# A change to a kernel

A Trainium2 kernel in raw Bass. Each change is traced through the code before it is run; then its result is given, and at the end why.

## The inputs

From the reference program:

~~~python
kernel_name = 'mk_gnn_ffn_d1_gnn_r8_df4d04'
~~~

The reference program's inputs, by name, type and shape:

~~~text
x: float32 [12500, 256]
src: int32 [200000]
dst: int32 [200000]
L0_gnn_W1: float32 [256, 256]
L0_gnn_b1: float32 [256]
L0_gnn_W2: float32 [256, 256]
L0_gnn_b2: float32 [256]
L0_gnn_W3: float32 [256, 256]
L0_gnn_b3: float32 [256]
L0_ffn_W_gat: float32 [256, 16]
L0_ffn_att_src: float32 [4, 4]
L0_ffn_att_dst: float32 [4, 4]
L0_ffn_b_gat: float32 [16]
L0_ffn_ln_gamma: float32 [16]
L0_ffn_ln_beta: float32 [16]
L0_ffn_W1: float32 [4, 256, 512]
L0_ffn_b1: float32 [4, 512]
L0_ffn_W2: float32 [4, 512, 256]
L0_ffn_b2: float32 [4, 256]
L0_ffn_edge_index: int32 [2, 131072]
~~~

## The kernel

This version passes the check below. Parts that the changes do not touch are left out, as marked.

~~~python
from contextlib import ExitStack
import concourse.bass as bass
from concourse import mybir
ALU = mybir.AluOpType
ACT = mybir.ActivationFunctionType
F32 = mybir.dt.float32
BF16 = mybir.dt.bfloat16
I32 = mybir.dt.int32
AX = mybir.AxisListType
P = 128
U = 16
SRC_BITS = 14
# ... lines 13 to 21 left out
        self.eng, self.sem, self.n = eng, sem, 0
# ... lines 23 to 26 left out
def build(nc, x, src, dst, gnn_w, gnn_b, w_gat, att_src, att_dst, b_gat, ln_gamma, ln_beta,
          ew1, eb1, ew2, eb2, edges2, out):
    N, D = x.shape
    NB = -(-N // P)
    TAIL = N - (NB - 1) * P
    KD = D // P
    NE, _, HID = ew1.shape
# ... lines 34 to 44 left out
    PAIRS = NB // 2
    assert 4 * LAPS * U + sum(LAST) == C1 and max(LAST) <= U and len(LAST) <= 4 and 0 < REST1 <= C1
# ... lines 47 to 52 left out
    key_dram = nc.dram_tensor("sorted_keys", (P * 2048,), I32).ap()
# ... lines 54 to 56 left out
    y_dram = nc.dram_tensor("expert_rows", (NB * P, NE, D), F32).ap()
    dst_dram = nc.dram_tensor("sorted_targets", (E1P // SEARCH, SEARCH), I32).ap()
    with ExitStack() as ctx:
# ... lines 60 to 62 left out
        def sem(name):
            s = nc.alloc_semaphore(name=name)
            phase_sems.append(s)
            return s
# ... lines 67 to 80 left out
        ones = sb("ones", [P, P])
        zeros = sb("zeros", [P, P])
        part = sb("partition_number", [P, 1])
        idx = [sb("idx1", [P, C1], I32), sb("idx2", [P, COLS2], I32)]
        keep1 = sb("keep_within_node", [P, C1])
        carry_from = sb("carry_from_partition", [P, P])
        fix_at = sb("row_of_leading_run", [P, 1], I32)
        take1 = sb("last_edge_of_gnn_node", [P, NB], I32)
        staged = sb("staged_indices", [P, 4, U], I32)
        unsorted_i = sb("unsorted_flag", [P, 1], I32)
        dinv = sb("dinv", [P, NB])
# ... lines 92 to 104 left out
        put_at = sb("first_edge_of_node", [P, NB], I32)
        take_at = sb("last_edge_of_node", [P, NB], I32)
        lonely = sb("node_without_edges", [P, NB])
        lead = sb("leading_run", [P, 4], I32)
# ... lines 109 to 112 left out
        gates = sb("gates", [P, NB, NE])
# ... lines 114 to 140 left out
        def make_hots(dve, rows, halves, lo16, hi16, s_made, s_free):
            lo, hi = hot_tiles(rows)
            dve.sem_inc(s_free, 2)
            with dve.Fori(0, halves // 2) as g:
                for a in range(2):
                    dve.wait_ge(s_free, g * 2 + (a + 1))
                    at = bass.ds(g * (2 * U) + a * U, U)
                    nc.vector.tensor_tensor(lo[a], iota_rep[0:rows],
                                            lo16[0:rows, at].unsqueeze(1).broadcast_to([rows, P, U]), ALU.is_equal)
                    nc.vector.tensor_tensor(hi[a], iota_rep[0:rows, 0:NB],
                                            hi16[0:rows, at].unsqueeze(1).broadcast_to([rows, NB, U]),
# ... lines 152 to 175 left out
        def partition_bits(link, pi, bits_i, bits, flips):
            link(nc.vector.tensor_copy(pi, part[:]))
# ... lines 178 to 184 left out
        def sort_keys(dve, link, keys, C, upper, bits, flips, t, s_turn, s_back, first=0):
# ... lines 186 to 188 left out
            for k in range(1, depth + 1):
                if k < depth:
                    lo = 2 if k == 1 else 1 << (k - 1)
                    hi = 4 if k == 1 else 3 << (k - 1)
                    mid = a.rearrange("p (g w) -> p g w", w=2 << k)[:, :, lo:hi]
                    link(nc.vector.tensor_scalar(mid, mid, -1.0, None, ALU.mult))
# ... lines 195 to 218 left out
        def sorted_in(keys, C):
            depth = C.bit_length() - 1
            return keys[sum(range(1, depth + 1)) + sum(j + 1 + depth for j in range(7)) & 1]
        def turn_keys(pe, keys, C, s_turn, s_back, first=0):
            depth = C.bit_length() - 1
            a, b = keys
            if sum(range(1, depth + 1)) % 2:
# ... lines 226 to 237 left out
        def exchange_parted(low, high, d, to, d_next):
            for t, op in enumerate((ALU.min, ALU.max)):
# ... lines 240 to 257 left out
        def sort_keys_parted(dve, link, whole, parts, turned_ps, C, low, bits, flips, t, s_turn, s_back):
# ... lines 259 to 261 left out
            def step(halves, d, d_next):
# ... lines 263 to 267 left out
            for k in range(1, depth + 1):
                d = 1 << (k - 1)
                if k == 1:
                    mid = whole.rearrange("p (g w) -> p g w", w=4)[:, :, 2:4]
                    link(nc.vector.tensor_scalar(mid, mid, -1.0, None, ALU.mult))
                elif k < depth:
                    for side in range(2):
                        mid = here[side].rearrange("p (g t r) -> p g t r", t=2, r=d)[:, :, 1 - side]
                        ins = nc.vector.tensor_scalar(mid, mid, -1.0, None, ALU.mult)
# ... lines 277 to 283 left out
                for j in range(k - 1, -1, -1):
                    d_next = 1 << (j - 1) if j else None if k == depth else 1 << k
                    step(parted_halves(whole, 1) if k == 1 else compact(1 << j), 1 << j, d_next)
                    yield
            for k in range(7):
                link(nc.vector.tensor_scalar(whole, whole, flips[:, k:k + 1], None, ALU.mult))
                for top in (k, depth - 1):
# ... lines 291 to 294 left out
                    for j in range(top, -1, -1):
                        d_next = 1 << (j - 1) if j else None
                        if j == top:
# ... lines 298 to 300 left out
                            step((low_here, higher), 1 << j, d_next)
                        else:
                            step(compact(1 << j), 1 << j, d_next)
# ... lines 304 to 310 left out
        class SecondGraph:
            def __init__(self):
                C = COLS2
                at = [P * U // 2, 0]
                def area(n, dt=F32, of=0):
                    home = (work[:], HG[:].rearrange("p b f -> p (b f)"))[of]
                    a = home[:, at[of]:at[of] + n]
                    at[of] += n
                    assert at[of] <= (2 * U * D, NB * GW)[of]
                    return a.bitcast(dt) if dt != F32 else a
                self.dst_i, self.src_i, self.tmp_i = area(C, I32), area(C, I32), area(C, I32)
# ... lines 322 to 327 left out
                self.column_at = at[1]
                self.column = area(C, F32, 1)
                self.pi, self.bits_i = area(1, I32), area(8, I32)
# ... lines 331 to 334 left out
                self.dump_at = at[0] - 2 * NB
# ... lines 336 to 342 left out
            def on_sync(self, sp):
                sp.dma_start(self.dst_i, edges2[1].rearrange("(p c) -> p c", p=P)).then_inc(self.s_in, 16)
                sp.dma_start(self.src_i, edges2[0].rearrange("(p c) -> p c", p=P)).then_inc(self.s_in, 16)
                sp.dma_start(first_dram[0:E2].rearrange("(p a b) f -> p a (b f)", p=P, a=32),
                             zeros[:].unsqueeze(1).broadcast_to([P, 32, P])).then_inc(self.s_z, 16)
                sp.dma_start(run_dram[E2:E2 + P], zeros[:, 0:RW]).then_inc(self.s_z, 16)
            def on_tensor(self, pe):
# ... lines 350 to 356 left out
                nc.tensor.matmul(ps[:, 6, 0:NB], ones[:], self.cnt, start=True, stop=True)
                nc.tensor.matmul(ps[:, 6, NB:2 * NB], lower[:], self.cnt, start=True, stop=True).then_inc(self.s_pre, 1)
            def on_vector(self, dve):
# ... lines 360 to 382 left out
                link(nc.vector.tensor_scalar(self.keys.bitcast(I32), src_i, KEY_BASE, None, ALU.bitwise_or))
# ... lines 384 to 388 left out
                for h in range(C // U):
                    yield
                    dve.wait_ge(self.s_used, h + 1)
                    at = slice(h * U, (h + 1) * U)
                    nc.vector.tensor_tensor(lo[h % 2], iota_ps.unsqueeze(2).broadcast_to([P, P, U]),
                                            lo16[:, at].unsqueeze(1).broadcast_to([P, P, U]), ALU.is_equal)
                    yield
                    nc.vector.tensor_tensor(hi[h % 2], iota_ps[:, 0:NB].unsqueeze(2).broadcast_to([P, NB, U]),
                                            hi16[:, at].unsqueeze(1).broadcast_to([P, NB, U]),
# ... lines 398 to 404 left out
                ki = self.keys.bitcast(I32)
# ... lines 406 to 430 left out
                nc.vector.tensor_scalar(tt0, firstf, -1.0, float(C - 1), ALU.add, ALU.min)
# ... lines 432 to 445 left out
                link(nc.vector.scalar_tensor_tensor(tt0, part[:], float(C), tt0, ALU.mult, ALU.add))
                nc.vector.tensor_copy(lead[:, 1:2], tt0)
                link(nc.vector.tensor_scalar(tt1, part[:], float(E2), None, ALU.add))
# ... lines 449 to 474 left out
        PER = NB // CHUNKS
        assert PER * CHUNKS == NB
        def moments(link, ready, sl=slice(0, NB)):
            st, m = stats[:, sl], mv[:, sl]
# ... lines 479 to 485 left out
        def order_and_normalise(src_ap, dst_ap):
            at = [P * U // 2]
            def area(n, dt=F32):
                a = work[:, at[0]:at[0] + n]
                at[0] += n
# ... lines 491 to 497 left out
            dst_i, tmp_i, column = area(C, I32), area(C, I32), area(C)
            rises = dst_f = tmp_i.bitcast(F32)
            keep = keep1[:]
            follow_i = area(1, I32)
            pi, bits_i = area(1, I32), area(8, I32)
# ... lines 503 to 508 left out
            assert at[0] <= second.dump_at
# ... lines 510 to 516 left out
            block_at = free[:, o:o + NB].bitcast(I32)
# ... lines 518 to 525 left out
            number = free[:, o:o + NB].bitcast(I32)
            assert o + NB <= NB * GW
            found = spare[:, 0:NB * SEARCH].bitcast(I32).rearrange("p (b s) -> p b s", s=SEARCH)
# ... lines 529 to 539 left out
            s_found = [ctx.enter_context(nc.semaphore(f"blocks_in{c}")) for c in range(CHUNKS)]
# ... lines 541 to 546 left out
            with nc.Block() as block:
# ... lines 548 to 563 left out
                def _(pool):
# ... lines 565 to 567 left out
                    nc.gpsimd.memset(ones[:], 1.0)
# ... lines 569 to 576 left out
                    nc.gpsimd.iota(part[:], pattern=[[0, 1]], base=0, channel_multiplier=1,
# ... lines 578 to 588 left out
                def _(dve):
# ... lines 590 to 595 left out
                    nc.vector.tensor_copy(iota_rep, iota[:].unsqueeze(2).broadcast_to([P, P, U]))
# ... lines 597 to 612 left out
                def _(pe):
                    pe.wait_ge(s_c, 1)
                    pe.wait_ge(s_all, 1)
                    nc.tensor.matmul(ps[:, 0, 0:1], ones[:], breaks, start=True, stop=True).then_inc(s_brk, 1)
# ... lines 617 to 620 left out
            with nc.Block() as block:
                @block.sync
                def _(sp):
                    def run():
                        sp.wait_ge(s_sorted, 1)
                        sp.dma_start(key_dram.rearrange("(p c) -> p c", p=P), sorted_in(keys, CK).bitcast(I32)).then_inc(s_kept, 16)
# ... lines 627 to 630 left out
                def _(dve):
                    def run():
# ... lines 633 to 636 left out
                        nc.vector.memset(keys[0].bitcast(I32)[:, C:CK], KEY_BASE | (1 << 2 * SRC_BITS) - 1)
                        link(nc.vector.tensor_scalar(keys[0].bitcast(I32)[:, 0:C], dst_i, KEY_BASE, None, ALU.bitwise_or))
# ... lines 639 to 652 left out
            with nc.Block() as block:
                @block.sync
                def _(sp):
# ... lines 656 to 658 left out
                    for j in range(2):
                        sp.dma_start(sums_dram[E1P + j * P:E1P + (j + 1) * P].rearrange("p (a f) -> p a f", f=P),
                                     zeros[:].unsqueeze(1).broadcast_to([P, D // P, P])).then_inc(s_z, 16)
                    for i in range(3):
                        sp.dma_start(gw_sb[:, i], gnn_w[i].rearrange("(k p) n -> p k n", p=P)).then_inc(s_w, 16)
                        sp.dma_start(gb_sb[:, i], gnn_b[i].rearrange("(a n) -> a n", a=1).broadcast_to([P, D])).then_inc(s_w, 16)
                    sp.dma_start(wg_sb[:, :, 0:HE], w_gat.rearrange("(k p) n -> p k n", p=P)).then_inc(s_w, 16)
                    for i, v in enumerate((att_src.rearrange("h e -> (h e)"), att_dst.rearrange("h e -> (h e)"),
                                           b_gat, ln_gamma, ln_beta)):
                        sp.dma_start(row16[:, i], v.rearrange("(a n) -> a n", a=1).broadcast_to([P, HE])).then_inc(s_w, 16)
                    sp.dma_start(eb1_sb[:].rearrange("p (e k) -> p e k", e=NE), eb1.rearrange("e (k p) -> p e k", p=P), allow_slow_non_contiguous=True).then_inc(s_w, 16)
                    for c in range(CHUNKS):
                        end = (c + 1) * PER
                        for s, mine in zip(s_t0, (by_dve, by_act)):
                            sp.wait_ge(s, sum(b < end for b in mine))
                        at = slice(c * PER * P, (c + 1) * PER * P)
                        sp.dma_start(table[at].rearrange("(b p) f -> p b f", p=P),
# ... lines 676 to 680 left out
                def _(pool):
                    pool.wait_ge(s_put, 16)
                    pool.wait_ge(s_blk, 1)
                    for c in range(CHUNKS):
                        for b in range(bounds[c], bounds[c + 1]):
                            nc.gpsimd.indirect_dma_start(
                                out=found[:, b], out_offset=None, in_=dst_dram,
                                in_offset=bass.IndirectOffsetOnAxis(ap=block_at[:, b:b + 1], axis=0)).then_inc(s_found[c], 16)
                @block.vector
                def _(dve):
                    link = Chain(dve, s_d3)
                    sampled = dst_i.rearrange("p (j s) -> p j s", s=SEARCH)[:, :, 0]
                    nc.vector.memset(lo16[:, SAMPLES:PADDED], float(NO_DST))
                    nc.vector.memset(hi16[:, SAMPLES:PADDED], float(NO_DST))
                    nc.vector.memset(blocks[:, NB:NB + 1], float(E1P // SEARCH))
# ... lines 696 to 714 left out
                    for c in range(CHUNKS):
                        sl, new = tiles_of(c), slice(bounds[c], bounds[c + 1])
# ... lines 717 to 721 left out
                        moments(link, s_ag, sl)
                        dve.wait_ge(s_found[c], 16 * n)
                        link(nc.vector.tensor_tensor(less[:, 0:n], found[:, new], number[:, new].unsqueeze(2).broadcast_to([P, n, SEARCH]),
                                                     ALU.is_lt))
# ... lines 726 to 728 left out
                        link(nc.vector.reciprocal(rstd[:, sl], rstd[:, sl]))
                        dve.wait_ge(s_innn, c + 1)
                        link(nc.vector.tensor_tensor(t[:, sl], ps[:, 7, P + c * PER:P + (c + 1) * PER], inside[:, sl], ALU.subtract))
                        link(nc.vector.scalar_tensor_tensor(cnt[:, sl], apart[:, sl], float(SEARCH), t[:, sl], ALU.mult, ALU.add))
                        dve.sem_inc(s_cc, 1)
                        dve.wait_ge(s_sq, c + 1)
                        link(nc.vector.reciprocal(dinv[:, sl], dinv[:, sl]))
                        link(nc.vector.tensor_tensor(rstd[:, sl], rstd[:, sl], dinv[:, sl], ALU.mult))
                        link(nc.vector.scalar_tensor_tensor(shift[:, sl], mv[:, sl, 0], -1.0, rstd[:, sl], ALU.mult, ALU.mult))
# ... lines 738 to 742 left out
                    nc.vector.tensor_copy(heads, dst_f[:, 0:1].broadcast_to([P, P]))
# ... lines 744 to 753 left out
                    nc.vector.tensor_scalar(tt0, firstf, -1.0, float(C - 1), ALU.add, ALU.min)
# ... lines 755 to 765 left out
                    link(nc.vector.scalar_tensor_tensor(tt0, part[:], float(C), tt0, ALU.mult, ALU.add))
                    link(nc.vector.tensor_scalar(tt1, part[:], float(E1P + P), None, ALU.add))
# ... lines 768 to 771 left out
                    link(nc.vector.scalar_tensor_tensor(begin, blocks[:, 0:NB], float(SEARCH), inside[:, 0:NB], ALU.mult, ALU.add))
                    link(nc.vector.tensor_scalar(has, cnt, 1.0, None, ALU.min))
                    link(nc.vector.tensor_tensor(t, begin, cnt, ALU.add))
                    link(nc.vector.tensor_scalar(t, t, -float(E1P + 1), None, ALU.add))
                    link(nc.vector.tensor_tensor(t, t, has, ALU.mult))
                    link(nc.vector.tensor_scalar(t, t, float(E1P), None, ALU.add))
                    link(nc.vector.tensor_copy(take1[:], t))
                @block.tensor
                def _(pe):
                    count_hots(pe, P, HALVES, ps[:, 5, 0:NB], s_hot, s_free, s_cnt)
                    pe.wait_ge(s_cc, 1)
                    nc.tensor.matmul(ps[:, 6, 0:NB], ones[:], cnt, start=True, stop=True)
# ... lines 784 to 798 left out
                def _(act):
                    act.dma_start(dst_dram.rearrange("(p j) s -> p (j s)", p=P), dst_i).then_inc(s_put, 16)
                    for c in range(CHUNKS):
                        sl = tiles_of(c)
                        act.wait_ge(s_ag, c + 1)
                        nc.scalar.activation(rstd[:, sl], mv[:, sl, 1], ACT.Sqrt, bias=eps[:, 0:1]).then_inc(s_sqr, 1)
                        act.wait_ge(s_cc, c + 2)
                        nc.scalar.activation(dinv[:, sl], cnt[:, sl], ACT.Sqrt, bias=ones[:, 0:1]).then_inc(s_sq, 1)
# ... lines 807 to 826 left out
        folded = gates[:].rearrange("p b e -> p (b e)")[:, 0:2 * KD * HE].rearrange("p (w k e) -> p w k e", w=2, k=KD)
# ... lines 828 to 838 left out
        s_sums = [ctx.enter_context(nc.semaphore(f"node_sums_in{r}")) for r in range(4)]
        s_fixout = ctx.enter_context(nc.semaphore("gnn_fix_rows_out"))
        def layer(l, s_stored=None):
# ... lines 842 to 866 left out
            tails = [(4 * LAPS + j, j, LAPS, size, 4 * LAPS * U + sum(LAST[:j])) for j, size in enumerate(LAST)]
            groups = lambda size: -(-size // 4)
            copies = 4 * 4 * LAPS + sum(groups(size) for size in LAST)
            row_base = [l * 16 * (U * LAPS + sum(t[3] for t in tails if t[1] == r)) for r in range(4)]
# ... lines 871 to 873 left out
            def on_scalar(act):
                act.sem_inc(s_free, FREE)
                def put(m, r):
                    nc.scalar.copy(staged[:, r], idx[0][:, bass.ds(m * U, U)]).then_inc(s_stg, 1)
# ... lines 878 to 935 left out
                def keep(n, r):
                    act.wait_ge(s_u, n + 5)
                    for a in range(2):
                        b = n * 2 + a
                        ins = nc.scalar.activation(acc[:, bass.ds(b * D, D)], ust[:, r, a], ACT.Copy,
                                                   scale=dinv[:, bass.ds(b, 1)])
                    ins.then_inc(s_a, 1)
                skewed(act, PAIRS, (0, turned), (4, activate), (5, keep), period=4)
            def on_gpsimd(pool):
# ... lines 945 to 947 left out
                def gather(m, r):
# ... lines 949 to 952 left out
                    for k in range(U):
                        nc.gpsimd.indirect_dma_start(
                            out=rows_in[r][:, k], out_offset=None, in_=table,
                            in_offset=bass.IndirectOffsetOnAxis(ap=staged[:, r, k:k + 1], axis=0),
# ... lines 957 to 960 left out
                for m, r, uses, size, c in tails:
                    pool.wait_ge(s_c, m * U + (U + 1))
                    for k in range(size):
                        nc.gpsimd.indirect_dma_start(
                            out=rows_in[r][:, k], out_offset=None, in_=table,
                            in_offset=bass.IndirectOffsetOnAxis(ap=idx[0][:, c + k:c + k + 1], axis=0),
# ... lines 967 to 970 left out
                nc.gpsimd.indirect_dma_start(
                    out=sums_dram, out_offset=bass.IndirectOffsetOnAxis(ap=fix_at[:, 0:1], axis=0),
                    in_=run_fixed, in_offset=None, compute_op=ALU.add).then_inc(s_fixout, 16)
                pool.wait_ge(s_fixout, 16 * (l + 1))
                for n in range(PAIRS):
                    if n >= 4:
                        pool.wait_ge(s_sums[n % 4], node_base[n % 4] + 32 * (n // 4))
                    for b in (2 * n, 2 * n + 1):
                        nc.gpsimd.indirect_dma_start(
                            out=acc[:, b * D:(b + 1) * D], out_offset=None, in_=sums_dram,
                            in_offset=bass.IndirectOffsetOnAxis(ap=take1[:, b:b + 1], axis=0)).then_inc(s_sums[n % 4], 16)
                if last:
                    for n in range(PAIRS):
                        pool.wait_ge(s_hc, n + 3)
                        for b in (2 * n, 2 * n + 1):
                            nc.gpsimd.indirect_dma_start(
                                out=first_dram, out_offset=bass.IndirectOffsetOnAxis(ap=put_at[:, b:b + 1], axis=0),
                                in_=HG[:, b, CH:GW], in_offset=None).then_inc(s_put, 16)
# ... lines 989 to 1052 left out
            def on_vector(dve):
                if last:
                    link = Chain(dve, s_lk)
                    for w in range(2):
                        link(nc.vector.tensor_tensor(folded[:, w], wg_sb[:, :, 0:HE],
                                                     row16[:, w].unsqueeze(1).broadcast_to([P, KD, HE]), ALU.mult))
# ... lines 1059 to 1084 left out
                if last:
# ... lines 1086 to 1095 left out
                    def bias(n):
# ... lines 1097 to 1099 left out
                        for a in range(2):
                            ins = nc.vector.scalar_tensor_tensor(ust[:, n % 4, a], ps[:, 2 + n % 2, a * D:(a + 1) * D],
                                                                 dinv[:, n * 2 + a:n * 2 + a + 1], gb_sb[:, l],
# ... lines 1103 to 1135 left out
                def add(n, r):
# ... lines 1137 to 1139 left out
                    nc.vector.tensor_tensor(flat2(zst[:, r]), acc[:, bass.ds(n * 2 * D, 2 * D)], flat2(selfs[:, r]),
                                            ALU.add).then_inc(s_z, 1)
                def bias(n, r):
                    dve.wait_ge(s_y, n + 5)
                    dve.wait_ge(s_a, n + 1)
                    for a in range(2):
                        ins = nc.vector.scalar_tensor_tensor(ust[:, r, a], ps[:, 4 + r, a * D:(a + 1) * D],
                                                             dinv[:, bass.ds(n * 2 + a, 1)], gb_sb[:, l],
# ... lines 1148 to 1151 left out
            def on_sync(sp):
# ... lines 1153 to 1156 left out
                def out_chunk(slot, size, c, done):
                    hold(sp, s_free, done)
                    sp.dma_start(sums_rows[:, bass.ds(c, size)], sums_out[slot][:, 0:size]).then_inc(s_out[slot], 16)
# ... lines 1160 to 1199 left out
                def own(n, r):
                    if not (isinstance(n, int) and n < 4):
                        hold(sp, s_z, n - 3)
                    sp.dma_start(selfs[:, r], table[bass.ds(n * 2 * P, 2 * P)].rearrange("(a p) f -> p a f", p=P)).then_inc(s_self[r], 16)
                def store(n, r):
                    hold(sp, s_a, n + 5)
                    sp.dma_start(table[bass.ds(n * 2 * P, 2 * P)].rearrange("(a p) f -> p a f", p=P),
                                 acc[:, bass.ds(n * 2 * D, 2 * D)].rearrange("p (a f) -> p a f", a=2)).then_inc(s_o, 16)
# ... lines 1208 to 1213 left out
        after = layer(1, first[5])
# ... lines 1215 to 1247 left out
        starts = [sum(PARTS[:i]) for i in range(NC)]
        assert sum(PARTS) == COLS2
        turns = [(NC + 1 - r) // 2 for r in range(2)]
        at = [0]
        def area(*shape):
# ... lines 1253 to 1255 left out
            a = acc[:, at[0]:at[0] + n]
            at[0] += n
# ... lines 1258 to 1264 left out
        at[0] += NH * CC
        pw = ps[:, 6:8].rearrange("p w (h c) -> p w h c", h=NH)
        xs = area(HE, CC)
        scanned = at[0]
        run = area(2, CC, RW)
        y0 = at[0]
        yst = area(4, 2, D)
        tails = area(3, CH)
        ends_m, ends_s = area(P + 1), area(P + 1)
        ends_e, ends_x, ends_t = area(2, P), area(P), area(P)
        fix, fixed = stats_flat[:, 0:RW], stats_flat[:, RW:2 * RW]
        fix_m, fix_e = area(NH), area(2, NH)
        fix_t = area(2, CH)
        x1t = area(2, 2, D)
# ... lines 1279 to 1288 stand in the diff
        o = SLOTS * 2 * D
        ring_y = [acc[:, o + j * slot:o + (j + 1) * slot] for j in range(2)]
        ring_y += [work[:, j * slot:(j + 1) * slot] for j in range(4)]
        free = onehot[:].rearrange("p a u m -> p (a u m)")
        ring_y += [free[:, j * slot:(j + 1) * slot] for j in range(2)]
        ring_y.append(acc[:, y0:y0 + slot])
        ring_y = [v.rearrange("p (a e f) -> p a e f", a=2, e=NE) for v in ring_y]
        o += 2 * slot
        small = acc[:, o:o + 2 * NB * HE].rearrange("p (a b e) -> p a b e", a=2, b=NB)
        o += 2 * NB * HE
        diags = [gw_sb[:].rearrange("p l k n -> p (l k n)")[:, 0:2 * NE * P], acc[:, o:o + 2 * NE * P]]
        diags = [v.rearrange("p (a e n) -> p a e n", a=2, e=NE) for v in diags]
        o += 2 * NE * P
# ... lines 1302 to 1307 stand in the diff
        node_rows = acc[:, scanned:scanned + NB * RW].rearrange("p (b f) -> p b f", f=RW)
        o = scanned + NB * RW
        sums = acc[:, o:o + NB * CH].rearrange("p (b f) -> p b f", f=CH)
        o += NB * CH
        u16 = acc[:, o:o + NB * HE].rearrange("p (b e) -> p b e", b=NB)
        assert o + NB * HE <= y0
        first_rows = run.rearrange("p a b c -> p (a b c)")[:, 0:COLS2 * NH].rearrange("p (c f) -> p c f", f=NH)
        first_lead = fix
        o = NE * KH * D + NE * D
        xt = work[:, o:o + 2 * 2 * D].rearrange("p (r a k n) -> p r a k n", r=2, a=2, k=KD)
        o += 2 * 2 * D
        hid = work[:, o:o + 2 * KH * 2 * P].rearrange("p (r k n) -> p r k n", r=2, k=KH)
        assert o + 2 * KH * 2 * P <= 2 * U * D
        s_lead = sem("lead_rows_in")
        PART = CC // 4
        s_rows = [[sem(f"edge_rows_in{r}_{j}") for j in range(4)] for r in range(2)]
        rows_due = lambda i, j: 16 * sum(max(0, min(PART, PARTS[k] - j * PART)) for k in range(i % 2, i + 1, 2))
        s_took, s_first, s_ade = sem("edge_rows_used"), sem("first_scores_in"), sem("target_scores_spread")
        s_sc, s_exp, s_run = sem("scores"), sem("exps"), sem("chunk_done")
        s_out = [sem(f"chunk_out{r}") for r in range(2)]
        s_top, s_fixrow, s_fixput = sem("tops_copied"), sem("fix_rows_in"), sem("fix_rows_out")
        s_node = [sem(f"node_rows_in{q}") for q in range(len(SPANS))]
# ... lines 1330 to 1335 stand in the diff
        s_gates, s_diag, s_mix = sem("gates_ready"), sem("diagonals_made"), sem("pair_mixed")
        s_tail, s_tailt, s_ende, s_endt, s_fixd, s_fixe, s_fixo = (sem(c) for c in (
            "tails_ready", "tails_turned", "ends_scores", "ends_exps", "ends_turned", "fix_scores", "fix_exps"))
        s_end2, s_fixed = sem("ends_to_turn"), sem("fix_done")
        s_c = sem("edge_chain")
        s_xt = [sem(f"xn_t_in{r}") for r in range(2)]
        s_yo = [sem(f"y_out{r}") for r in range(4)]
        s_up, s_gl, s_dn, s_yc = (sem(c) for c in ("up_done", "gelu_done", "down_done", "expert_stored"))
        LAG = 6
        scan_at, exps_at, keep_at = {}, {}, {}
        for i in range(NC - 2):
            g = LAG * (i + 1)
# ... lines 1348 to 1354 left out
        with nc.Block() as block:
            @block.gpsimd
            def _(pool):
# ... lines 1358 to 1360 left out
                nc.gpsimd.indirect_dma_start(
                    out=first_lead, out_offset=None, in_=gat_table,
                    in_offset=bass.IndirectOffsetOnAxis(ap=lead[:, 0:1], axis=0)).then_inc(s_lead, 16)
                for i in range(NC):
                    if i >= 2:
                        pool.wait_ge(s_took, i - 1)
                    for c in range(PARTS[i]):
                        nc.gpsimd.indirect_dma_start(
                            out=rows[:, i % 2, c], out_offset=None, in_=gat_table,
                            in_offset=bass.IndirectOffsetOnAxis(ap=idx[1][:, starts[i] + c:starts[i] + c + 1], axis=0),
                        ).then_inc(s_rows[i % 2][c // PART], 16)
                for r in range(2):
                    pool.wait_ge(s_out[r], 16 * turns[r])
                nc.gpsimd.indirect_dma_start(
                    out=fix, out_offset=None, in_=run_dram,
                    in_offset=bass.IndirectOffsetOnAxis(ap=lead[:, 1:2], axis=0)).then_inc(s_fixrow, 16)
                pool.wait_ge(s_fixed, 1)
                nc.gpsimd.indirect_dma_start(
                    out=run_dram, out_offset=bass.IndirectOffsetOnAxis(ap=lead[:, 2:3], axis=0),
                    in_=fixed, in_offset=None).then_inc(s_fixput, 16)
                pool.wait_ge(s_fixput, 16)
                for b in range(NB):
# ... lines 1383 to 1388 stand in the diff
            def _(sp):
                on_sync(sp)
                def load(g):
                    sp.dma_start(xt[:, g % 2].rearrange("p a k n -> p a (k n)"),
                                 xnt_dram[g * 2:g * 2 + 2].rearrange("a p f -> p a f")).then_inc(s_xt[g % 2], 16)
                def load_x1(g):
                    sp.dma_start(x1t[:, g % 2], x1_dram[g * 2 * P:(g * 2 + 2) * P].rearrange("(a p) f -> p a f", p=P)).then_inc(s_x1[g % 2], 16)
                def load_rows(g):
                    r = g % SLOTS
                    sp.dma_start(ring_y[r], y_dram[g * 2 * P:(g * 2 + 2) * P].rearrange("(a p) e f -> p a e f", p=P)).then_inc(s_yin[r], 16)
                load(0)
                for x in range(NE):
                    sp.dma_start(w1[:, x], ew1[x].rearrange("(k p) n -> p k n", p=P)).then_inc(s_ew[x], 16)
                    sp.dma_start(w2[:, x], ew2[x].rearrange("(k p) n -> p k n", p=P)).then_inc(s_ew[x], 16)
                    if x == 0:
                        sp.dma_start(b2.rearrange("p e n -> p (e n)"), eb2.rearrange("(a e) n -> a (e n)", a=1).broadcast_to([P, NE * D])).then_inc(s_b2, 16)
                load_x1(0)
                load(1)
                for g in range(PAIRS):
                    for x in range(NE):
# ... lines 1409 to 1414 left out
                        sp.dma_start(y_dram[g * 2 * P:(g * 2 + 2) * P, x].rearrange("(a p) f -> p a f", p=P),
                                     yst[:, x]).then_inc(s_yo[x], 16)
                        if (g, x) == (PAIRS - 1, 0):
                            sp.wait_ge(s_run, NC)
                            load_rows(0)
                            load_rows(1)
                for x in range(NE):
                    sp.wait_ge(s_yo[x], 16 * PAIRS)
                for g in range(2, SLOTS):
                    load_rows(g)
                for g in range(PAIRS):
                    r = g % SLOTS
                    sp.wait_ge(s_step, steps_until[g + 1])
                    if g < PAIRS - 1:
                        sp.dma_start(out[g * 2 * P:(g * 2 + 2) * P].rearrange("(a p) f -> p a f", p=P),
                                     ring_x[:, r]).then_inc(s_rout[r], 16)
# ... lines 1431 to 1437 stand in the diff
                    sp.wait_ge(s_rout[r], 16 * ((PAIRS - 1 - r) // SLOTS + 1 + (r == (PAIRS - 1) % SLOTS)))
            @block.tensor
            def _(pe):
                on_tensor(pe)
                def down(g, x):
                    pe.wait_ge(s_gl, g * NE + (x + 3))
                    pe.wait_ge(s_yc, g * NE + (x + 1))
                    for a in range(2):
                        to = ps[:, 4 + x % 2, a * D:(a + 1) * D]
                        for m in range(KH):
                            mm = nc.tensor.matmul(to, hid[:, x % 2, m, a * P:(a + 1) * P], w2[:, x, m],
# ... lines 1449 to 1472 left out
                        for j in range(3):
                            mm = nc.tensor.transpose(ps[0:CH, 6, j * P:(j + 1) * P], tails[:, j], ident[:])
                        mm.then_inc(s_tailt, 1)
                def turn_ends(x):
                    if x == 0:
                        pe.wait_ge(s_end2, 1)
                        nc.tensor.transpose(ps[:, 7, 0:CH], ends_s[0:CH, 0:P], ident[0:CH, 0:CH])
                        nc.tensor.transpose(ps[:, 7, CH:2 * CH], ends_m[0:CH, 0:P], ident[0:CH, 0:CH]).then_inc(s_fixd, 1)
                body(PAIRS - 3, 0, (PAIRS - 3) // 2 + 1)
                body(PAIRS - 2, 1, (PAIRS - 3) // 2 + 1, turn_tails)
                body(PAIRS - 1, 0, (PAIRS - 1) // 2 + 1, turn_ends)
# ... lines 1484 to 1490 stand in the diff
                        for x in range(NE):
                            mm = nc.tensor.matmul(ps[:, k % 4, a * D:(a + 1) * D], diags[k % 2][:, a, x], ring_y[r][:, a, x],
                                                  start=(x == 0), stop=(x == NE - 1), skip_group_check=True)
                    mm.then_inc(s_mix, 1)
            @block.scalar
            def _(act):
                on_scalar(act)
                act.sem_inc(s_gl, 2)
                def pair(g, between):
                    for x in range(NE):
                        act.wait_ge(s_up, g * NE + x + 1)
# ... lines 1502 to 1541 left out
                def node_exps(q):
                    sl = slice(2 * SPANS[q][0], 2 * SPANS[q][1])
                    act.wait_ge(s_e, q + 1)
                    nc.scalar.activation(both[:, :, sl], both[:, :, sl], ACT.Exp).then_inc(s_ee, 1)
                def node_std(q):
                    sl = slice(2 * SPANS[q][0], 2 * SPANS[q][1])
                    act.wait_ge(s_rv, 2 * q + 1)
                    nc.scalar.activation(rstd[:, sl], mv[:, sl, 0], ACT.Sqrt, bias=eps[:, 0:1], scale=1.0 / HE).then_inc(s_rs, 1)
                def gate_exps(q):
                    sl = slice(2 * SPANS[q][0], 2 * SPANS[q][1])
                    act.wait_ge(s_rv, 2 * q + 2)
                    nc.scalar.activation(gates[:, sl], u16[:, sl, 2 * NE:3 * NE], ACT.Exp).then_inc(s_re, 1)
                def diagonals(g):
                    k = g // 2
                    act.wait_ge(s_gates, group_of(g) + 1)
                    if k >= 2:
                        act.wait_ge(s_mix, k - 1)
                    for a in range(2):
                        for x in range(NE):
                            ins = nc.scalar.activation(diags[k % 2][:, a, x], ident[:], ACT.Copy,
                                                       scale=gates[:, g * 2 + a, x:x + 1])
                    ins.then_inc(s_diag, 1)
                node_exps(0)
                node_std(0)
                gate_exps(0)
                for g in range(PAIRS):
                    if g % 2:
# ... lines 1569 to 1575 stand in the diff
            def _(dve):
                on_vector(dve)
                link = Chain(dve, s_c)
                dve.wait_ge(s_x1out, 16 * PAIRS)
                dve.wait_ge(s_b2, 16)
                dve.sem_inc(s_yc, 2)
                def pair(g, between):
                    for x in range(NE):
                        n = g * NE + x
                        if g >= 1:
                            dve.wait_ge(s_yo[x], 16 * g)
                        if x == 0:
                            dve.wait_ge(s_x1[g % 2], 16 * (g // 2 + 1))
                        link(nc.vector.tensor_tensor(yst[:, x], x1t[:, g % 2], b2[:, x].unsqueeze(1).broadcast_to([P, 2, D]), ALU.add))
# ... lines 1590 to 1599 left out
                def chunk(i):
# ... lines 1601 to 1619 left out
                    link(nc.vector.tensor_tensor(ze, top[:, :, 0:n], reset2[:, cols].unsqueeze(1).broadcast_to([P, NH, n]), ALU.add))
# ... lines 1621 to 1623 left out
                    for j in range(NH):
                        if j == NH // 2:
                            yield
                        ins = nc.vector.tensor_tensor(xe[:, j * NE:(j + 1) * NE], h[:, :, j * NE:(j + 1) * NE].rearrange("p c e -> p e c"),
                                                      pk[:, j].unsqueeze(1).broadcast_to([P, NE, n]), ALU.mult)
# ... lines 1629 to 1659 left out
                def ends_of_partitions():
# ... lines 1661 to 1664 left out
                    nc.vector.tensor_copy(tails[:, 1, 0:HE].rearrange("p (h e) -> p h e", e=NE),
                                          tail[:, CH:RW].unsqueeze(2).broadcast_to([P, NH, NE]))
                    link(nc.vector.tensor_scalar(tails[:, 2], ones[:, 0:CH], lead_f[:, 0:1], None, ALU.mult))
# ... lines 1668 to 1684 left out
                def fix_rows():
# ... lines 1686 to 1689 left out
                    nc.vector.tensor_tensor(fix_e[:, 0], fix[:, CH:RW], fix_m, ALU.subtract)
                    link(nc.vector.tensor_tensor(fix_e[:, 1], c_m, fix_m, ALU.subtract))
                    dve.sem_inc(s_fixe, 1)
                    nc.vector.tensor_copy(fixed[:, CH:RW], fix_m)
                    dve.wait_ge(s_fixo, 1)
                    for w, v in enumerate((fix[:, 0:CH], c_s)):
                        nc.vector.tensor_tensor(fix_t[:, w, 0:HE].rearrange("p (h e) -> p h e", e=NE),
                                                v[:, 0:HE].rearrange("p (h e) -> p h e", e=NE),
                                                fix_e[:, w].unsqueeze(2).broadcast_to([P, NH, NE]), ALU.mult)
                        link(nc.vector.tensor_tensor(fix_t[:, w, HE:CH], v[:, HE:CH], fix_e[:, w], ALU.mult))
                    link(nc.vector.tensor_tensor(fixed[:, 0:CH], fix_t[:, 0], fix_t[:, 1], ALU.add))
# ... lines 1701 to 1706 stand in the diff
                    g0, g1 = SPANS[q]
                    sl, n = slice(2 * g0, 2 * g1), 2 * (g1 - g0)
                    rows_q, em, tp, ow, sm, gt = node_rows[:, sl], emx[:, sl], tops[:, sl], own[:, sl], sums[:, sl], gates[:, sl]
                    a16, t16, u16_q, m, rs = small[:, 0, sl], small[:, 1, sl], u16[:, sl], mv[:, sl], rstd[:, sl]
                    over = lambda v: v.broadcast_to([P, n, HE])
                    row = lambda i: over(row16[:, i].unsqueeze(1))
                    dve.wait_ge(s_node[q], 16 * n)
                    link(nc.vector.tensor_tensor(em, rows_q[:, :, CH:RW], lonely[:, sl].unsqueeze(2).broadcast_to([P, n, NH]), ALU.add))
                    link(nc.vector.tensor_tensor(tp, em, ow, ALU.max))
                    nc.vector.tensor_tensor(both[:, 0, sl], em, tp, ALU.subtract)
                    link(nc.vector.tensor_tensor(both[:, 1, sl], ow, tp, ALU.subtract))
# ... lines 1718 to 1720 left out
                    for j in range(NH):
                        heads = slice(j * NE, (j + 1) * NE)
                        nc.vector.tensor_tensor(sm[:, :, heads], rows_q[:, :, heads],
                                                both[:, 0, sl, j:j + 1].broadcast_to([P, n, NE]), ALU.mult)
                        nc.vector.tensor_tensor(a16[:, :, heads], HG[:, sl, heads],
                                                both[:, 1, sl, j:j + 1].broadcast_to([P, n, NE]), ALU.mult)
                    link(nc.vector.tensor_tensor(sm[:, :, HE:CH], rows_q[:, :, HE:CH], both[:, 0, sl], ALU.mult))
                    yield
                    nc.vector.tensor_tensor(sm[:, :, 0:HE], sm[:, :, 0:HE], a16, ALU.add)
                    link(nc.vector.tensor_tensor(sm[:, :, HE:CH], sm[:, :, HE:CH], both[:, 1, sl], ALU.add))
# ... lines 1731 to 1733 left out
                    for j in range(NH):
                        link(nc.vector.tensor_tensor(a16[:, :, j * NE:(j + 1) * NE], sm[:, :, j * NE:(j + 1) * NE],
                                                     em[:, :, j:j + 1].broadcast_to([P, n, NE]), ALU.mult))
# ... lines 1737 to 1747 left out
                    link(nc.vector.tensor_tensor(t16, a16, over(rs.unsqueeze(2)), ALU.mult))
# ... lines 1749 to 1751 left out
                    link(nc.vector.tensor_reduce(gt, t16.rearrange("p b (h e) -> p b e h", e=NE), AX.X, ALU.add))
                    link(nc.vector.tensor_scalar(gt, gt, 1.0 / NH, None, ALU.mult))
                    wins, beat, ex = u16_q[:, :, 0:NE], u16_q[:, :, NE:NE + 1], u16_q[:, :, 2 * NE:3 * NE]
                    link(nc.vector.memset(u16_q, 0.0))
                    for lo in range(NE):
                        yield
                        for hi in range(lo + 1, NE):
                            link(nc.vector.tensor_tensor(beat, gt[:, :, lo:lo + 1], gt[:, :, hi:hi + 1], ALU.is_ge))
                            link(nc.vector.tensor_tensor(wins[:, :, lo:lo + 1], wins[:, :, lo:lo + 1], beat, ALU.add))
                            link(nc.vector.tensor_tensor(beat, gt[:, :, lo:lo + 1], gt[:, :, hi:hi + 1], ALU.is_lt))
                            link(nc.vector.tensor_tensor(wins[:, :, hi:hi + 1], wins[:, :, hi:hi + 1], beat, ALU.add))
                    link(nc.vector.tensor_reduce(m[:, :, 1], gt, AX.X, ALU.max))
                    link(nc.vector.tensor_tensor(ex, gt, m[:, :, 1:2].broadcast_to([P, n, NE]), ALU.subtract))
                    dve.sem_inc(s_rv, 1)
                    yield
                    dve.wait_ge(s_re, q + 1)
                    link(nc.vector.scalar_tensor_tensor(ex, wins, float(NE - 2), gt, ALU.is_ge, ALU.mult))
# ... lines 1769 to 1774 stand in the diff
                    pass
                for g in range(PAIRS):
                    r = g % SLOTS
                    q = group_of(g)
                    if g % 2:
# ... lines 1780 to 1796 stand in the diff
                        at = g - AHEAD[q]
                        last_turn = g == SPANS[q + 1][0] - 1
                        for _ in range(12 if last_turn else ROUTE_STEPS[at] if at < len(ROUTE_STEPS) else 0):
                            next(groups[q + 1], None)
        end_phase()
INS = ["x", "src", "dst", "L0_gnn_W1", "L0_gnn_b1", "L0_gnn_W2", "L0_gnn_b2", "L0_gnn_W3", "L0_gnn_b3",
       "L0_ffn_W_gat", "L0_ffn_att_src", "L0_ffn_att_dst", "L0_ffn_b_gat", "L0_ffn_ln_gamma", "L0_ffn_ln_beta",
       "L0_ffn_W1", "L0_ffn_b1", "L0_ffn_W2", "L0_ffn_b2", "L0_ffn_edge_index"]
def kernel(**inputs):
    import numpy as np
    import concourse.bacc as bacc
    from concourse.bass_utils import run_bass_kernel_spmd
# ... lines 1809 to 1821 left out
~~~

## The check

Each version is built for the chip and then run in the instruction-level simulator with its race detector on. The run must end, and the outputs must be finite and agree with the reference within bounds. A version can fail by a data race, a semaphore race, a deadlock, NaN or inf, wrong values, a read of memory that it has not written, or a refusal by the build. The simulator fills memory that was never written with NaN and refuses most reads of bytes that still belong to an earlier tile.

## Change 1, to the kernel above

~~~diff
--- before.py
+++ after.py
@@ -1279,10 +1279,13 @@
         assert at[0] <= NB * D
         SLOTS = 9
         SPANS = ((0, 6), (6, 17), (17, 32), (32, PAIRS))
-        AHEAD = (0, 8, 23)
-        ROUTE_STEPS = (1, 2, 2, 2, 2, 2, 1)
-        steps_until = [0] + [s0 + 8 * (g % 2 == 0) + (g % 2) for g, s0 in enumerate(
-            [8 * ((g + 1) // 2) + g // 2 for g in range(PAIRS)])]
+        AHEAD = (0, 6, 17)
+        ROUTE_STEPS = (3, 3, 3, 3)
+        chosen_rows = lambda g: g % 2 == 0 and g >= 14
+        terms = lambda g: 2 if chosen_rows(g) else NE
+        whole_rows_due = lambda g: 16 * sum(not chosen_rows(k) for k in range(g % SLOTS, g + 1, SLOTS))
+        chosen_number = lambda g: sum(chosen_rows(k) for k in range(g))
+        steps_until = [sum(1 if k % 2 else 2 * terms(k) for k in range(g)) for g in range(PAIRS + 1)]
         group_of = lambda g: sum(g >= g1 for _, g1 in SPANS)
         slot = 2 * NE * D
         ring_x = acc[:, 0:SLOTS * 2 * D].rearrange("p (s a f) -> p s a f", s=SLOTS, a=2)
@@ -1302,6 +1305,7 @@
         both = acc[:, o:o + 2 * NB * NH].rearrange("p (w b h) -> p w b h", w=2, b=NB)
         o += 2 * NB * NH
         tops = acc[:, o:o + NB * NH].rearrange("p (b h) -> p b h", h=NH)
+        row_at, row_gate = tops.bitcast(I32)[:, :, 0:2], tops[:, :, 2:4]
         o += NB * NH
         own = acc[:, o:o + NB * NH].rearrange("p (b h) -> p b h", h=NH)
         assert o + NB * NH <= scanned and len(ring_y) == SLOTS and 2 * NE * P <= 3 * KD * D
@@ -1330,6 +1334,7 @@
         s_e, s_ee = sem("node_scores"), sem("node_exps")
         s_rs, s_re, s_rv = sem("route_std"), sem("route_exp"), sem("route_var")
         s_yin = [sem(f"y_in{r}") for r in range(SLOTS)]
+        s_chosen = [sem(f"chosen_rows_in{r}") for r in range(5)]
         s_x1 = [sem(f"x1_in{r}") for r in range(2)]
         s_rout = [sem(f"rows_out{r}") for r in range(SLOTS)]
         s_step = sem("expert_added")
@@ -1383,6 +1388,18 @@
                     nc.gpsimd.indirect_dma_start(
                         out=node_rows[:, b], out_offset=None, in_=run_dram,
                         in_offset=bass.IndirectOffsetOnAxis(ap=take_at[:, b:b + 1], axis=0)).then_inc(s_node[group_of(b // 2)], 16)
+                for x in range(NE):
+                    pool.wait_ge(s_yo[x], 16 * PAIRS)
+                for g in range(PAIRS):
+                    if chosen_rows(g):
+                        r = g % SLOTS
+                        pool.wait_ge(s_gates, group_of(g) + 1)
+                        pool.wait_ge(s_rout[r], 16 * (g // SLOTS))
+                        for a in range(2):
+                            for j in range(2):
+                                nc.gpsimd.indirect_dma_start(
+                                    out=ring_y[r][:, a, j], out_offset=None, in_=y_dram.rearrange("n e f -> (n e) f"),
+                                    in_offset=bass.IndirectOffsetOnAxis(ap=row_at[:, g * 2 + a, j:j + 1], axis=0)).then_inc(s_chosen[chosen_number(g) % 5], 16)
                 for q, (g0, g1) in enumerate(SPANS):
                     pool.wait_ge(s_node[q], 32 * (g1 - g0))
             @block.sync
@@ -1431,7 +1448,7 @@
                     else:
                         sp.dma_start(out[g * 2 * P:g * 2 * P + P], ring_x[:, r, 0]).then_inc(s_rout[r], 16)
                         sp.dma_start(out[g * 2 * P + P:N], ring_x[0:TAIL, r, 1]).then_inc(s_rout[r], 16)
-                    if g >= 1 and g + SLOTS - 1 < PAIRS:
+                    if g >= 1 and g + SLOTS - 1 < PAIRS and not chosen_rows(g + SLOTS - 1):
                         sp.wait_ge(s_rout[(g - 1) % SLOTS], 16 * ((g - 1) // SLOTS + 1))
                         load_rows(g + SLOTS - 1)
                 for r in range(SLOTS):
@@ -1484,7 +1501,7 @@
                 for g in range(1, PAIRS, 2):
                     k, r = g // 2, g % SLOTS
                     pe.wait_ge(s_diag, k + 1)
-                    pe.wait_ge(s_yin[r], 16 * (g // SLOTS + 1))
+                    pe.wait_ge(s_yin[r], whole_rows_due(g))
                     if k >= 4:
                         pe.wait_ge(s_step, steps_until[g - 8 + 1])
                     for a in range(2):
@@ -1569,7 +1586,7 @@
                         diagonals(g)
                     q = group_of(g) + 1
                     if q < len(SPANS):
-                        for step, at in ((node_exps, 0), (node_std, 2), (gate_exps, 5)):
+                        for step, at in ((node_exps, 0), (node_std, 1), (gate_exps, 3)):
                             if g == min(AHEAD[q - 1] + at, SPANS[q][0] - 1):
                                 step(q)
             @block.vector
@@ -1701,6 +1718,10 @@
                     dve.sem_inc(s_fixed, 1)
                 for g in range(PAIRS):
                     pair(g, between)
+                first_row = dinv[:, 0:NB]
+                link(nc.vector.tensor_tensor_scan(first_row, ones[:, 0:NB], ones[:, 0:NB], 0.0, ALU.add, ALU.max))
+                link(nc.vector.tensor_scalar(first_row, first_row, float(P * NE), -float(P * NE), ALU.mult, ALU.add))
+                link(nc.vector.scalar_tensor_tensor(first_row, part[:].broadcast_to([P, NB]), float(NE), first_row, ALU.mult, ALU.add))
                 link(nc.vector.tensor_tensor(own, HG[:, :, HE:CH], ad, ALU.add))
                 link(nc.vector.scalar_tensor_tensor(own, own, 0.2, own, ALU.mult, ALU.max))
                 def route(q):
@@ -1769,6 +1790,22 @@
                     link(nc.vector.tensor_reduce(m[:, :, 0], ex, AX.X, ALU.add))
                     link(nc.vector.reciprocal(rs, m[:, :, 0]))
                     link(nc.vector.tensor_tensor(gt, ex, rs.unsqueeze(2).broadcast_to([P, n, NE]), ALU.mult))
+                    if any(chosen_rows(g) for g in range(g0, g1)):
+                        lost = lambda x: wins[:, :, x:x + 1]
+                        gate = lambda x: gt[:, :, x:x + 1]
+                        link(nc.vector.tensor_scalar(wins, wins, float(NE - 2), None, ALU.is_lt))
+                        link(nc.vector.scalar_tensor_tensor(ex[:, :, 0:1], lost(1), 1.0, lost(0), ALU.add, ALU.mult))
+                        link(nc.vector.scalar_tensor_tensor(ex[:, :, 1:2], lost(2), 1.0, lost(3), ALU.add, ALU.mult))
+                        link(nc.vector.tensor_scalar(ex[:, :, 1:2], ex[:, :, 1:2], -1.0, float(NE - 1), ALU.mult, ALU.add))
+                        link(nc.vector.tensor_tensor(ex[:, :, 0:2], ex[:, :, 0:2],
+                                                     first_row[:, sl].unsqueeze(2).broadcast_to([P, n, 2]), ALU.add))
+                        link(nc.vector.tensor_copy(row_at[:, sl], ex[:, :, 0:2]))
+                        for j, (near, mid, far) in enumerate(((0, 1, 2), (3, 2, 1))):
+                            of = row_gate[:, sl, j:j + 1]
+                            link(nc.vector.tensor_tensor(of, lost(mid), gate(far), ALU.mult))
+                            link(nc.vector.tensor_tensor(of, of, gate(mid), ALU.add))
+                            link(nc.vector.tensor_tensor(of, of, lost(near), ALU.mult))
+                            link(nc.vector.tensor_tensor(of, of, gate(near), ALU.add))
                     dve.sem_inc(s_gates, 1)
                 groups = [route(q) for q in range(len(SPANS))]
                 for _ in groups[0]:
@@ -1780,17 +1817,21 @@
                         dve.wait_ge(s_mix, g // 2 + 1)
                         nc.vector.tensor_copy(flat2(ring_x[:, r]), ps[:, g // 2 % 4]).then_inc(s_step, 1)
                     else:
-                        dve.wait_ge(s_yin[r], 16 * (g // SLOTS + 1))
+                        if chosen_rows(g):
+                            dve.wait_ge(s_chosen[chosen_number(g) % 5], 64 * (chosen_number(g) // 5 + 1))
+                        else:
+                            dve.wait_ge(s_yin[r], whole_rows_due(g))
                         n = steps_until[g]
-                        for x in range(NE):
+                        share = row_gate if chosen_rows(g) else gates
+                        for x in range(terms(g)):
                             for a in range(2):
                                 if x > 0:
                                     dve.wait_ge(s_step, n - 1)
                                     nc.vector.scalar_tensor_tensor(
-                                        ring_x[:, r, a], ring_y[r][:, a, x], gates[:, g * 2 + a, x:x + 1], ring_x[:, r, a],
+                                        ring_x[:, r, a], ring_y[r][:, a, x], share[:, g * 2 + a, x:x + 1], ring_x[:, r, a],
                                         ALU.mult, ALU.add).then_inc(s_step, 1)
                                 else:
-                                    nc.vector.tensor_scalar(ring_x[:, r, a], ring_y[r][:, a, x], gates[:, g * 2 + a, x:x + 1], None,
+                                    nc.vector.tensor_scalar(ring_x[:, r, a], ring_y[r][:, a, x], share[:, g * 2 + a, x:x + 1], None,
                                                             ALU.mult).then_inc(s_step, 1)
                                 n += 1
                     if q + 1 < len(SPANS) and g >= AHEAD[q]:
~~~

### Trace

1. Hunks in order.
   - Constants: `AHEAD`, `ROUTE_STEPS`, `steps_until` change. New: `chosen_rows` (even g >= 14), `terms`, `whole_rows_due`, `chosen_number`.
   - `row_at` and `row_gate` alias columns 0:2 and 2:4 of `tops`.
   - Five semaphores `s_chosen`.
   - GpSimd: four row gathers per chosen pair, from `y_dram` into `ring_y[r][:, a, 0:2]`.
   - Sync: `load_rows` skipped for chosen pairs.
   - Tensor: the wait on `s_yin[r]` uses `whole_rows_due(g)`.
   - Scalar: route steps placed at offsets 0, 1, 3.
   - Vector: `first_row` built in `dinv`.
   - Vector `route`: indices and two gates for groups with chosen pairs.
   - Vector mixing: two terms for chosen pairs, new waits.

2. `steps_until`: an odd pair adds 1, an unchosen even pair 8, a chosen one 4. Values: [0]=0, [1]=8, [2]=9, [14]=63, [15]=67, [16]=68. The Vector engine at g=14 runs `range(terms(g))` = 2 terms by 2 halves, so 4 increments: 63 to 67. At x=1, a=0, n=65 and the wait is 64, so the x=0, a=0 result has landed. At x=1, a=1 the wait is 65. The count matches Sync's `steps_until[g + 1]` and Tensor's `steps_until[g - 8 + 1]`.

3. `s_yin` counts. Slot 5 serves g = 5, 14, 23, 32, 41. Loads occur for 5, 23 and 41 only. `whole_rows_due(5)`=16 and `whole_rows_due(23)`=32. Sync issues `load_rows(23)` at g=15, after `s_rout[5]` reaches 32, meaning pair 14 is stored. Slot 0 up to g=27: 0, 9, 18 (chosen), 27; due at 27 is 48, with loads 0, 9 and 27. Can two loads mix on one semaphore? The later load follows the store of the pair before it in the slot, which follows the earlier load's consumption. No mix.

4. Slot reuse by GpSimd. For g=14, `pool.wait_ge(s_rout[r], 16 * (g // SLOTS))` is 16: pair 5 has been stored, and its store follows the Vector copy, which follows Tensor's `s_mix`. So `ring_y[5]` is no longer read. For g=18, slot 0 needs 32, the store of pair 9. The last chosen g follows the same formula, as (g-9)//9+1 = g//9. Does the Vector engine overwrite `ring_x[r]` while its store still reads? Its wait on `s_chosen` follows a gather issued only after that same `s_rout` wait. Closed.

5. `s_chosen` aliasing. Numbers n and n+5 share a semaphore; their pairs are g and g+10. Gather g+10 waits for the store of g+1, which needs `steps_until[g + 2]`, produced after the Vector engine passed its wait for g. The wait is `64 * (chosen_number(g) // 5 + 1)`, all four DMAs of 16. The Trainium skill's GpSimd/DMA page on the increment of 16 warns about in-flight DMAs sharing a semaphore; here the wait takes the full total of the only group in flight, so no partial mix can satisfy it.

6. Source data. Are `y_dram` rows written before the gathers? GpSimd waits `s_yo[x]` >= 16*PAIRS for all x; every pair stores all 128 partitions of both blocks, padded ones included. `(n e) f` gives row n*4+e of D elements, matching `ring_y[r][:, a, j]`.

7. `first_row`. The scan computes state = max(1+state, 1) from 0: 1, 2, 3, and so on. Times 512 minus 512 gives 0, 512, 1024. Adding 4 times the partition number gives (b*128+p)*4, exact in fp32. `dinv` is [P, NB], so it fits. Its printed last readers are the GNN layer's bias and keep; the Vector engine waits `s_x1out` 16*PAIRS before this work. Lines of the last layer are omitted, but the printed reads feed those outputs. `ones` is 128 wide and set by memset.

8. Index algebra. `wins` holds a total order 0..3; lost = wins < 2, so exactly two are lost. Slot 0 is (lost1+1)*lost0: not lost0 gives 0; lost0 only gives 1; both lost give 2. Slot 1 is 3-(lost2+1)*lost3: 3, 2 or 1. With chosen {1,2}: lost0=1, lost1=0 gives 1; lost3=1, lost2=0 gives 2. With {2,3}: 2 and 3. With {0,1}: 0 and 3-2=1. All are in bounds.

9. Gate algebra. For (0,1,2): ((lost1*g2)+g1)*lost0+g0. Chosen {1,2}: (0+g1)*1+0 = g1, as g0 was masked to zero. Chosen {2,3}: g2. Chosen {0,2}: g0. For (3,2,1), {0,1}: ((1*g1)+0)*1+0 = g1. `wins` is turned into flags after its last printed use as a count; `ex` is overwritten after `gt` is formed. Every step goes through `link`.

10. Alias of `tops`. `tp` in `route(q)` is written early from `em` and `ow` for slice `sl`, and its printed uses are the two subtractions. `row_at` and `row_gate` overwrite the same slice later on the same engine. Other groups use disjoint slices. The region ends before `scanned`; `ring_y[8]` begins at `y0`, beyond it. GpSimd and the Vector engine read after `s_gates`, or in program order after linked writes.

11. Can the denser schedule deadlock? Twelve steps formerly ran as 1,2,2,2,2,2,1 and now 3,3,3,3. The yields of lines 1718 to 1751 are partly hidden, so the first `s_rv` increment must be bounded. In the old run with AHEAD 0, Scalar at g=2 sat in `node_std` while the Vector engine at g=3 needed `diagonals(3)`; that completed only if `s_rv` was raised within the first 5 steps. The new offset 1 ends after 6 steps, so it is raised there. The same argument puts `s_e` in step 1 and the second `s_rv` within 11 steps (old AHEAD 23: offset 6 is g=29, odd), which new offset 3 covers.

12. The reverse direction: the Vector engine at offset d waits for Scalar at the same or an earlier offset. Scalar there needs `diagonals(g)`: `s_gates` of a finished group and `s_mix` >= k-1, the mix of pair g-4. Could the Vector engine wait for a Scalar step placed later? The `s_ee` wait may stand in step 2 or later, now possibly offset 0, where `node_exps` stands. The `s_rs` wait follows the first `s_rv`; if it falls in step 4 to 6 it meets `node_std` at offset 1. Could it be in steps 2 or 3? In the old run that would be offset 1, g=1, with Scalar reaching g=2 freely, so that is not excluded by the old schedule. In the new run it would be offset 0.

13. Following step 12: with the Vector engine held at g=AHEAD (0, 6, 17), Scalar goes on to AHEAD+1 (1, 7, 18). That needs `diagonals(1)` or `diagonals(7)`, gated on `s_mix` of pairs far behind (k=3 needs `s_mix` >= 2, pair 3) and gates already ready. It proceeds. `gate_exps` at offset 3 with the Vector engine up to three pairs behind needs at g=9 only `s_mix` >= 3, pair 5. All free. g=17 needs `s_gates` 3, and group 2 ends by g=16.

14. GpSimd order: all node-row gathers precede the chosen ones, so `route(3)` never waits behind a blocked gather. Gather g waits on gates of its group and pair g-9, both strictly earlier Vector work. The late `s_node` waits stay harmless. The five added semaphores cannot be totalled from the printed lines.

15. Forecast: no fault found. The riskiest new access is the gather into `ring_y[r]` with the shared `s_chosen` count; `pool.wait_ge(s_rout[r], 16 * (g // SLOTS))` closes both. Residual doubt lies in hidden last readers of `dinv` and `tops`. The version should pass.

Verdict before the run: it passes the check (chance of passing: 88 in 100).

### Result

The version passed the check. It also gave the right result on a Trainium2 chip.

## Why change 1 passed

A near version deadlocked:

~~~text
DeadlockException: Deadlock detected!
simulate(): machine quiescent with 18 timeline(s) still parked — deadlock:
  core 0 I-18598: parked on SemWait { wait: SyncWait { sync_type: semaphore, id: 188, ant_name: Some("rows_out7"), wait_mode: sem_ge_imm, wait_value: Some(16), wait_reg: None }, receive_overhead_ns: 8 }
  core 0 I-19896: parked on SemWait { wait: SyncWait { sync_type: semaphore, id: 190, ant_name: Some("expert_added"), wait_mode: sem_ge_imm, wait_value: Some(36), wait_reg: None }, receive_overhead_ns: 0 }
[cut]
~~~

From that version to this one:

~~~diff
--- before.py
+++ after.py
@@ -1280,5 +1280,5 @@
         SLOTS = 9
         SPANS = ((0, 6), (6, 17), (17, 32), (32, PAIRS))
-        AHEAD = (0, 5, 11)
+        AHEAD = (0, 6, 17)
         ROUTE_STEPS = (3, 3, 3, 3)
         chosen_rows = lambda g: g % 2 == 0 and g >= 14
~~~

Most fragile is the coupling of `AHEAD` to `SPANS`. Scalar takes `q = group_of(g) + 1` and issues a step only when `g == min(AHEAD[q - 1] + at, SPANS[q][0] - 1)`. A target below the start of the preceding span is therefore never hit. `AHEAD = (0, 6, 17)` equals the span starts, so `node_exps`, `node_std` and `gate_exps` fire at 0, 1, 3; 6, 7, 9; and 17, 18, 20.

The near version had 5 and 11. At g=5 `q` is still 1, and at g=6 it is 2 with the target 5 already past, so `node_exps(2)` is never issued. `node_std(2)` fires at g=6 and waits for `s_rv` >= 5. Vector enters `route(2)` at g=6 and likely parks on `s_ee` (that wait is left out). Scalar therefore never reaches `diagonals(7)`.

The message fits. `steps_until[7]` is 35 and `steps_until[8]` is 36, so the park on `expert_added` 36 is likely Sync before it stores pair 7. The park on `rows_out7` 16 is likely GpSimd at chosen pair 16: slot 7, `16 * (16 // 9)`. It needs that store.

The rule comes from the code; the message confirms the stall. With the steps issued, `s_rout` protects slot reuse and the full 64 on `s_chosen` protects the gathers.

The trace in hindsight. The forecast was right. Steps 3 to 5 settled slot reuse and the semaphore totals, and step 9 the gate algebra. The deadlock question was decided in steps 11 to 13, which took the Scalar steps to fire at offsets 0, 1 and 3 without testing `g == min(AHEAD[q - 1] + at, SPANS[q][0] - 1)` against `group_of(g)`. That test is what the near version fails. Steps 11 and 12 inferred where the waits fall among left-out lines from the old schedule, and step 7 rested on printed readers of `dinv`. The result settles these doubts and the room for five more semaphores. The trace named no fault.

To carry over. When a schedule constant is retuned and one engine fires a step by equality on a loop index while the group number comes from the same index, enumerate the indices at which every step fires and confirm that none is skipped.
